# Layer-norm output turned by block DMAs and a Vector-engine transpose instead of TensorE, from the third batch on

A Trainium2 kernel in raw Bass, reviewed for correctness before it was run.

## The reference

~~~python
import numpy as np
import jax
import jax.numpy as jnp
def _softmax(x, axis=-1):
    return jax.nn.softmax(x, axis=axis)
def _gelu(x):
    return jax.nn.gelu(x, approximate=True)
def _silu(x):
    return jax.nn.silu(x)
def _sigmoid(x):
    return jax.nn.sigmoid(x)
def _layernorm(x, axis=-1, eps=1e-05):
    m = jnp.mean(x, axis=axis, keepdims=True)
    v = jnp.var(x, axis=axis, keepdims=True)
    return (x - m) / jnp.sqrt(v + eps)
def _scatter_add(tgt, idx, src, axis=0):
    return tgt.at[idx].add(src)
def _segment_sum(src, seg, n):
    return jax.ops.segment_sum(src, seg, n)
kernel_name = 'mk_sandwich_d1_jaxref_r8_1482c4'
def setup_inputs(seed: int=0):
    np.random.seed(seed)
    _w = jnp.asarray
    def _L0_attn_setup():
        import jax, jax.numpy as jnp
        import numpy as np
        B, N, E = (2, 256, 256)
        H, D = (16, 128)
        BASE = 10000.0
        def rope(t, offset=0):
            d = t.shape[-1]
            pos = jnp.arange(t.shape[1], dtype=jnp.float32) + offset
            inv = BASE ** (-jnp.arange(0, d, 2, dtype=jnp.float32) / d)
            ang = pos[:, None] * inv[None, :]
            cos = jnp.cos(ang)[None, :, None, :]
            sin = jnp.sin(ang)[None, :, None, :]
            t1, t2 = (t[..., :d // 2], t[..., d // 2:])
            return jnp.concatenate([t1 * cos - t2 * sin, t2 * cos + t1 * sin], axis=-1)
        key = jax.random.key(seed)
        ks = jax.random.split(key, 6)
        s = lambda k, shape, fan: jax.random.normal(k, shape, jnp.float32) / np.sqrt(fan)
        return {'x': jax.random.normal(ks[0], (B, N, E), jnp.float32), 'Wq': s(ks[1], (H * D, E), E), 'Wkv': s(ks[2], (2 * D, E), E), 'Wkvh': s(ks[3], (2 * H, E), E), 'Wg': s(ks[4], (2 * H, E), E), 'Wout': s(ks[5], (E, H * D), H * D)}
    _L0_attn_in = _L0_attn_setup()
    def _L0_ffn_setup():
        import jax, jax.numpy as jnp
        import numpy as np
        GROUP_SIZE = 64
        def ternary_quant(w_fp32, g=GROUP_SIZE):
            w = w_fp32.astype(jnp.bfloat16)
            w_g = w.reshape(-1, g)
            scale = jnp.clip(jnp.mean(jnp.abs(w_g), axis=-1, keepdims=True), 1e-08, None)
            q = jnp.clip(jnp.round(w_g / scale), -1, 1)
            w_hat = (q * scale).reshape(w.shape)
            return w + jax.lax.stop_gradient(w_hat - w)
        def rms_norm(x):
            eps = jnp.finfo(x.dtype).eps.astype(jnp.float32)
            xf = x.astype(jnp.float32)
            inv = jax.lax.rsqrt(jnp.mean(xf * xf, axis=-1, keepdims=True) + eps)
            return (xf * inv).astype(x.dtype)
        key = jax.random.key(seed)
        k1, k2, k3 = jax.random.split(key, 3)
        B, S, D = (2, 256, 256)
        H = 4 * D
        x = jax.random.normal(k1, (B, S, D), dtype=jnp.float32).astype(jnp.bfloat16)
        w_gate_up = jax.random.normal(k2, (2 * H, D), dtype=jnp.float32) * 0.02
        w_proj = jax.random.normal(k3, (D, H), dtype=jnp.float32) * 0.02
        return {'x': x, 'w_gate_up': w_gate_up, 'w_proj': w_proj}
    _L0_ffn_in = _L0_ffn_setup()
    _d = {'L0_attn_x': _L0_attn_in['x'], 'L0_attn_Wq': _L0_attn_in['Wq'], 'L0_attn_Wkv': _L0_attn_in['Wkv'], 'L0_attn_Wkvh': _L0_attn_in['Wkvh'], 'L0_attn_Wg': _L0_attn_in['Wg'], 'L0_attn_Wout': _L0_attn_in['Wout'], 'L0_ffn_w_gate_up': _L0_ffn_in['w_gate_up'], 'L0_ffn_w_proj': _L0_ffn_in['w_proj']}
    _x0 = _d['L0_attn_x']
    _d['L0_attn_x'] = jax.random.normal(jax.random.fold_in(jax.random.key(seed), 1), (16, 256, 256), dtype=_x0.dtype)
    del _x0
    return _d
def reference(L0_attn_x, L0_attn_Wq, L0_attn_Wkv, L0_attn_Wkvh, L0_attn_Wg, L0_attn_Wout, L0_ffn_w_gate_up, L0_ffn_w_proj):
    def _L0_attn_ref(x, Wq, Wkv, Wkvh, Wg, Wout):
        import jax, jax.numpy as jnp
        import numpy as np
        B, N, E = (2, 256, 256)
        H, D = (16, 128)
        BASE = 10000.0
        def rope(t, offset=0):
            d = t.shape[-1]
            pos = jnp.arange(t.shape[1], dtype=jnp.float32) + offset
            inv = BASE ** (-jnp.arange(0, d, 2, dtype=jnp.float32) / d)
            ang = pos[:, None] * inv[None, :]
            cos = jnp.cos(ang)[None, :, None, :]
            sin = jnp.sin(ang)[None, :, None, :]
            t1, t2 = (t[..., :d // 2], t[..., d // 2:])
            return jnp.concatenate([t1 * cos - t2 * sin, t2 * cos + t1 * sin], axis=-1)
        b, n, _ = x.shape
        q = (x @ Wq.T).reshape(b, n, H, D)
        kv = x @ Wkv.T
        kv_head = x @ Wkvh.T
        g = x @ Wg.T
        log_f = jnp.concatenate([jnp.zeros((b, 1, 2 * H), jnp.float32), jax.nn.log_sigmoid(g)], axis=1)
        log_f_cumsum = jnp.cumsum(log_f, axis=1)[:, :-1]
        kv_head = kv_head * jnp.exp(log_f_cumsum)
        kv_head = jnp.cumsum(kv_head, axis=1)
        kp, vp = (kv[..., :D], kv[..., D:])
        kh, vh = (kv_head[..., :H], kv_head[..., H:])
        k = jnp.einsum('bnd,bnh->bnhd', kp, kh)
        v = jnp.einsum('bnd,bnh->bnhd', vp, vh)
        q = rope(q)
        k = rope(k)
        scale = 1.0 / np.sqrt(D)
        scores = jnp.einsum('bnhd,bmhd->bhnm', q, k) * scale
        mask = jnp.tril(jnp.ones((n, n), bool))
        scores = jnp.where(mask[None, None], scores, -jnp.inf)
        p = jax.nn.softmax(scores, axis=-1)
        o = jnp.einsum('bhnm,bmhd->bnhd', p, v).reshape(b, n, H * D)
        return o @ Wout.T
    def _L0_ffn_ref(x, w_gate_up, w_proj):
        import jax, jax.numpy as jnp
        import numpy as np
        GROUP_SIZE = 64
        def ternary_quant(w_fp32, g=GROUP_SIZE):
            w = w_fp32.astype(jnp.bfloat16)
            w_g = w.reshape(-1, g)
            scale = jnp.clip(jnp.mean(jnp.abs(w_g), axis=-1, keepdims=True), 1e-08, None)
            q = jnp.clip(jnp.round(w_g / scale), -1, 1)
            w_hat = (q * scale).reshape(w.shape)
            return w + jax.lax.stop_gradient(w_hat - w)
        def rms_norm(x):
            eps = jnp.finfo(x.dtype).eps.astype(jnp.float32)
            xf = x.astype(jnp.float32)
            inv = jax.lax.rsqrt(jnp.mean(xf * xf, axis=-1, keepdims=True) + eps)
            return (xf * inv).astype(x.dtype)
        wq_gu = ternary_quant(w_gate_up)
        gu = jnp.einsum('bsd,hd->bsh', x, wq_gu)
        gate, up = jnp.split(gu, 2, axis=-1)
        h = jax.nn.silu(gate) * up
        hn = rms_norm(h)
        wq_p = ternary_quant(w_proj)
        return jnp.einsum('bsh,dh->bsd', hn, wq_p)
    x = L0_attn_x
    x = x + _layernorm(_L0_attn_ref(_layernorm(x, axis=-1), L0_attn_Wq, L0_attn_Wkv, L0_attn_Wkvh, L0_attn_Wg, L0_attn_Wout), axis=-1)
    x = x + _layernorm(_L0_ffn_ref(_layernorm(x, axis=-1), L0_ffn_w_gate_up, L0_ffn_w_proj), axis=-1)
    return x
_drawn_inputs = setup_inputs
def setup_inputs(seed=0):
    import zlib
    import numpy as np
    out = dict(_drawn_inputs(seed))
    spreads = {}
    factors = {}
    for name, (base, spread) in spreads.items():
        noise = np.random.default_rng([zlib.crc32(name.encode()), seed]).standard_normal(out[name].shape)
        drawn = base * np.exp(spread * noise) if base else spread * noise
        out[name] = jnp.asarray(drawn.astype(out[name].dtype))
    for name, factor in factors.items():
        out[name] = (out[name] * factor).astype(out[name].dtype)
    return out
~~~

## The kernel before

This version passed the check below.

Parts that the change does not touch are left out, as marked.

~~~python
from contextlib import ExitStack
import numpy as np
import concourse.bass as bass
from concourse import mybir
F32 = mybir.dt.float32
F32R = mybir.dt.float32r
BF16 = mybir.dt.bfloat16
ACT = mybir.ActivationFunctionType
ALU = mybir.AluOpType
AX = mybir.AxisListType
P = 128
BATCH, N, E = 16, 256, 256
H, D = 16, 128
FF = 4 * E
GROUP = 64
LN_EPS = 1e-5
RMS_EPS = float(np.finfo(np.float32).eps)
ROPE_BASE = 10000.0
NT = N // P
ET = E // P
TILES = BATCH * NT
HP = 2
PAIRS = H // HP
STEPS = BATCH * PAIRS
FT = FF // P
MASKED = -1e30
ARENA = 15360
LAG = dict(project=0, cos=0, swap=0, key=0, rope=1, score=1, softmax=2, turn=3, value=4, out=5)
DRAIN = LAG["out"] + 3
VH_STEP = 1
FRONT = dict(turn=0, split=0, split_lo=1, keys=1, gates=2, gates_one=2, key_swap=2, key_cos=3, key_sin=3, key_rope=4,
             decay_a=3, decay_b=4, coef=5, weigh=5, sum=5, store=6, made=5, taken=5, turned=6, values_hi=7, values_lo=7, vh=7)
AHEAD = dict(stats_a=3, stats_b=4, invert=5, norm_a=6, norm_b=7)
FIRST = dict(stats_a=0, stats_b=0, invert=0, norm_a=1, norm_b=1, turn=2, split=2, split_lo=3, keys=3, gates=4,
             gates_one=4, key_swap=4, key_cos=5, key_sin=6, key_rope=6, decay_a=5, decay_b=6, coef=6, weigh=6, sum=6,
             store=6, values=6, values_hi=7, values_lo=7, vh_late=7)
TAIL = dict(copy=5, stats=7, invert=9, norm_a=11, norm_b=12, add=14)
TAIL_LAST = dict(copy=5, stats=6, invert=6, norm_a=7, norm_b=7, add=7)
FLAG = dict(stats=0, norm=1, turn=1, up=2, sum=3, down=3, z=3, out=4)
FDRAIN = FLAG["out"]
FLEAD = 8
UNIT0 = dict(stats=-4, invert=-3, norm_a=-2, norm_b=-1, turn=0, split=0, split_lo=1, up=PAIRS + 1, multiply=PAIRS + 2)
FSTART = PAIRS + 1
FC = 2
WSTEP = dict(cast=5, sum=6, scale=7, above=9, below=10, decide=14, sign=16, change=17, finish=18, turn=23, copy=23,
             store_chunk=23, next_load=13)
CHUNKS = 6
ROUND = 2 * PAIRS
ROWS_STEP = 1
KH_LEAD = 2
PLACE_DVE = {PAIRS - 6: 0, PAIRS - 4: 1, PAIRS - 2: 2, PAIRS: 3}
PLACE_POOL = {PAIRS: 4, PAIRS + 1: 5}
def sandwich_kernel(nc, x, wq, wkv, wkvh, wg, wout, wgu, wproj, rope, out):
    ctx = ExitStack()
    with ctx:
        def sb(name, shape, dt=F32):
            return ctx.enter_context(nc.sbuf_tensor(name, shape, dt))
        def sem(name):
            return ctx.enter_context(nc.semaphore(name))
        X = sb("X", [P, TILES, E])
        wq_hi = sb("wq_hi", [P, ET, H, D], F32R)
        wq_lo = sb("wq_lo", [P, ET, H, D], F32R)
        wkv_hi = sb("wkv_hi", [P, ET, 2 * D], F32R)
        wkv_lo = sb("wkv_lo", [P, ET, 2 * D], F32R)
        whg_hi = sb("whg_hi", [P, ET, P], F32R)
        whg_lo = sb("whg_lo", [P, ET, P], F32R)
        wo_hi = sb("wo_hi", [P, H, E], F32R)
        wo_lo = sb("wo_lo", [P, H, E], F32R)
        tables = sb("tables", [P, 4, N])
        ident = sb("ident", [P, P])
        ident_bf = sb("ident_bf", [P, P], BF16)
        mask = sb("mask", [P, HP * P])
        ones = sb("ones", [P, 1])
        minus_half = sb("minus_half", [P, NT])
        eps = sb("eps", [P, 1])
        cosq, sinq, cosk, sink = (tables[:, i, :] for i in range(4))
        xt_hi = [sb(f"xt_hi{i}", [P, ET, N], F32R) for i in range(2)]
        xt_lo = [sb(f"xt_lo{i}", [P, ET, N], F32R) for i in range(2)]
        vals_hi = [sb(f"vals_hi{i}", [P, NT, D], F32R) for i in range(2)]
        vals_lo = [sb(f"vals_lo{i}", [P, NT, D], F32R) for i in range(2)]
        vh_col = [sb(f"vh_col{i}", [P, NT, 2 * H]) for i in range(2)]
        o_hi_all = sb("o_hi", [P, 2, HP, N], F32R)
        o_lo_all = sb("o_lo", [P, 2, HP, N], F32R)
        o_hi = [o_hi_all[:, i, :, :] for i in range(2)]
        o_lo = [o_lo_all[:, i, :, :] for i in range(2)]
        spare = sb("spare", [P, 2 * NT * E])
        pt_split = sb("pt_split", [P, 2, 2, 6 * P], F32R)
        pt_hi, pt_lo = ([pt_split[:, j, i, :] for i in range(2)] for j in range(2))
        arena = sb("arena", [P, ARENA])
        used = [0]
        def carve(*shape):
# ... lines 92 to 107 left out
        T = [carve(HP, 3 * P) for _ in range(2)]
# ... lines 109 to 130 left out
        QF = 4
# ... lines 132 to 175 left out
        z_agg = small3[:, 30:34].rearrange("p (t a) -> p t a", a=2)
        z_rstd = small3[:, 34:36]
        z_floor = [small3[:, 36 + 2 * i:38 + 2 * i] for i in range(2)]
        x2_minus, x2_bias = small3[:, 40:42], small3[:, 42:44]
        z_minus, z_bias = small3[:, 44:46], small3[:, 46:48]
        minus_one = small3[:, 48:50]
        rows_dram = nc.dram_tensor("w_rows", [CHUNKS + 1, P, FF], F32, kind="Internal").ap()
        tern_dram = nc.dram_tensor("w_tern_t", [CHUNKS, P, FF // 2], F32, kind="Internal").ap()
        kh_dram = nc.dram_tensor("kh_rows", [BATCH, H, N], F32, kind="Internal").ap()
        psum = ctx.enter_context(nc.psum_tensor("psum", [P, 8, 512], F32))
        bank = [psum[:, i, :] for i in range(8)]
        Q_BANK, O_BANK, Y_BANK, F_BANK = bank[0], bank[5], bank[6], bank[7]
        S_BANK, PT_BANK = bank[1:3], bank[3:5]
        Z_BANK = [bank[4], bank[6]]
        heads = lambda ap, n: ap.rearrange("p (h n) -> p h n", n=n)
        consts = sem("consts")
        zeroed = sem("zeroed")
        tables_in = sem("tables_in")
        x_first, x_second, x_half, x_rest = (sem(f"x_{k}") for k in ("first", "second", "half", "rest"))
        w_in = {k: sem(f"w_in_{k}") for k in ("q0", "q1", "kv", "hg", "o")}
        w_turned, w_hi_done, w_lo_done = sem("w_turned"), sem("w_hi_done"), sem("w_lo_done")
        ln1_stats, ln1_aggr, ln1_eps, ln1_inv, ln1_biased, ln1_done = (
            sem(f"ln1_{k}") for k in ("stats", "aggr", "eps", "inv", "biased", "done"))
        xt_turned, xt_hi_done, xt_lo_done = sem("xt_turned"), sem("xt_hi_done"), sem("xt_lo_done")
        kg_ready, k_swapped, k_cos_done, k_sin_done, k_ready = (
            sem(k) for k in ("kg_ready", "k_swapped", "k_cos_done", "k_sin_done", "k_ready"))
        gate_exp, gate_one, decay_done, coef_done, kvw_done, cum_done = (
            sem(k) for k in ("gate_exp", "gate_one", "decay_done", "coef_done", "kvw_done", "cum_done"))
        v_ready, v_hi_done, v_lo_done, vh_turned, vh_copied = (
            sem(k) for k in ("v_ready", "v_hi_done", "v_lo_done", "vh_turned", "vh_copied"))
        v_made, v_taken = sem("v_made"), sem("v_taken")
        kh_stored, kh_spread = sem("kh_stored"), sem("kh_spread")
        y_copied, ln2_stats, ln2_aggr, ln2_eps, ln2_inv, ln2_biased = (
            sem(k) for k in ("y_copied", "ln2_stats", "ln2_aggr", "ln2_eps", "ln2_inv", "ln2_biased"))
        ln2_done, x1_done = sem("ln2_done"), sem("x1_done")
        ln1_neg, ln2_neg = sem("ln1_neg"), sem("ln2_neg")
        last_lo_done = sem("last_lo_done")
        q_ready, q_swapped, q_cosined, q_sined, q_roped = (
            sem(k) for k in ("q_ready", "q_swapped", "q_cosined", "q_sined", "q_roped"))
        kh_in = [sem(f"kh_in{i}") for i in range(4)]
# ... lines 216 to 240 left out
        def pair_at(g0, s, lag):
# ... lines 242 to 244 left out
            return g, (s - lag) % PAIRS, s < lag
        def front_at(g0, s, stage):
            if g0 == 0 and FIRST.get(stage) == s:
                return PAIRS
# ... lines 249 to 260 left out
        def chunk_at(g0, s, stage):
            at = g0 + s - PAIRS - WSTEP[stage]
            if at % ROUND == 0 and 0 <= at < CHUNKS * ROUND:
                return PAIRS + at
        def chunks_turned(c0):
            return min(CHUNKS, max(0, (c0 - PAIRS - ROUND) // ROUND))
        def chunks_done(c0, of=1):
# ... lines 268 to 303 left out
        LATER, LATER_STEPS = 2 + QF // 2, (4, 7, 11, 15, 17, 18)
        FIRST_BANK = S_BANK[1]
# ... lines 306 to 327 left out
        def _(sp):
# ... lines 329 to 344 left out
            def address(value):
                return value if isinstance(value, int) else sp.snap(value)
            def store_kh(c0, par):
                row = kh_flat[bass.ds(address(c0 * (H * N // PAIRS)), H * N)]
                sp.wait_ge(cum_done, c0 + PAIRS)
                sp.dma_start(row.rearrange("(h n) -> h n", n=N), kv_cum[par][0:H, :]).then_inc(kh_stored, 16)
            def spread_kh(g0, p):
                g = g0 + p
                if isinstance(g, int) and not g < STEPS:
                    return
                row = kh_flat[bass.ds(address(g * (H * N // PAIRS)), HP * N)]
                at_least(sp, k_scaled, g - 3)
                if p % PAIRS == 0:
                    sp.wait_ge(kh_stored, g * (16 // PAIRS) + 16)
                elif is_first(g, -1):
                    sp.wait_ge(kh_stored, 16)
                sp.dma_start(kh_all[p % 4], row.rearrange("(h n) -> h n", n=N).partition_broadcast(P))\
                  .then_inc(kh_in[p % 4], 16)
            def batch(g0, par, steps):
                for s in range(steps):
                    if isinstance(g0, int) and g0 == STEPS - PAIRS and s == 0:
                        sp.wait_ge(wt_in, 16 + 16 * CHUNKS)
                        sp.wait_ge(wt_stored, 16 + 16 * CHUNKS)
                        for c in range(CHUNKS):
                            sp.dma_start(w_final[c], tern_dram[c]).then_inc(wt_back, 16)
                    c0 = front_at(g0, s, "store")
                    if c0 is not None:
                        store_kh(c0, 1 - par)
                    if not is_first(g0, s) and not is_first(g0, s - 1):
                        spread_kh(g0, s + KH_LEAD)
                    if isinstance(g0, int) and g0 == 0 and s >= ROWS_STEP and s < ROWS_STEP + CHUNKS:
                        c = min(1 + s - ROWS_STEP, CHUNKS - 1)
                        o, i_ = rows_dram[1 + s - ROWS_STEP], pr_rows[c - (CHUNKS - ET)] if c >= CHUNKS - ET else gu_rows[c]
                        if c < CHUNKS - ET:
                            o = o.rearrange("p (t e) -> p t e", e=E)
                        sp.dma_start(o, i_).then_inc(wt_rows, 16)
                    if isinstance(g0, int) and g0 == 0 and s == PAIRS - 1:
                        sp.wait_ge(w_turned, len(turns))
                        sp.dma_start(w_stage.rearrange("p (t e) -> p t e", e=E), gu_rows[0]).then_inc(wt_in, 16)
                        sp.dma_start(X[:, half:TILES, :], tile_rows[:, half:TILES, :]).then_inc(x_rest, 16)
                    c0 = chunk_at(g0, s, "next_load")
                    if c0 is not None:
                        rows = rows_flat[bass.ds(address(c0 * (P * FF // ROUND) + P * FF // 2), P * FF)]
                        sp.wait_ge(wt_rows, 16 * CHUNKS)
                        sp.dma_start(w_stage, rows.rearrange("(p f) -> p f", f=FF)).then_inc(wt_in, 16)
                    c0 = chunk_at(g0, s, "store_chunk")
                    if c0 is not None:
                        rows = tern_flat[bass.ds(address(c0 * (P * FF // 2 // ROUND) - P * FF // 4), P * FF // 2)]
                        sp.wait_ge(wt_copied, chunks_done(c0) + ROUND)
                        sp.dma_start(rows.rearrange("(p f) -> p f", f=FF // 2), w_turned_bf).then_inc(wt_stored, 16)
            store_kh(0, 0)
            for p in range(1, KH_LEAD + 2):
# ... lines 397 to 400 left out
            with sp.Fori(0, BATCH - 3, 2) as u:
                for i in range(2):
                    rows = out_rows[:, bass.ds(address((u + i) * NT), NT), :]
                    sp.wait_ge(res_done, u + i + 1)
                    sp.dma_start(rows, res[i]).then_inc(stored[i], 16)
            sp.wait_ge(res_done, BATCH - 1)
            sp.dma_start(out_rows[:, TILES - 2 * NT:TILES - NT, :], res[0]).then_inc(stored[0], 16)
            for t in range(NT):
                sp.wait_ge(*((tile_done, t + 1) if t < NT - 1 else (res_done, BATCH)))
                sp.dma_start(out_rows[:, TILES - NT + t, :], res[1][:, t, :]).then_inc(stored[1], 16)
            sp.wait_ge(stored[0], 16 * BATCH // 2)
            sp.wait_ge(stored[1], 16 * BATCH // 2 + 16)
        @block.gpsimd
        def _(pool):
# ... lines 415 to 427 left out
            def invert_x(c0):
# ... lines 429 to 436 left out
                pool.wait_ge(ln1_neg, c0 + PAIRS)
                nc.gpsimd.tensor_tensor(ln1_bias, ln1_minus, ln1_rstd, ALU.mult).then_inc(ln1_biased, PAIRS)
            def key_sin(c0):
                pool.wait_ge(k_swapped, c0 + PAIRS)
                nc.gpsimd.tensor_tensor(k_swap, k_swap, sink, ALU.mult).then_inc(k_sin_done, PAIRS)
            def key_rope(c0, par):
                pool.wait_ge(k_sin_done, c0 + PAIRS)
                pool.wait_ge(k_cos_done, c0 + PAIRS)
                at_least(pool, k_scaled, c0 - PAIRS)
                nc.gpsimd.tensor_tensor(keys[par], k_cos, k_swap, ALU.add).then_inc(k_ready, PAIRS)
            def invert_y(c0):
                pool.wait_ge(ln2_aggr, c0 + PAIRS)
# ... lines 449 to 456 left out
            def residual(c0):
                pool.wait_ge(ln2_done, c0 + 2 * PAIRS)
                xs = x_tiles(c0)
                nc.gpsimd.tensor_tensor(xs, xs, y_norm, ALU.add).then_inc(x1_done, PAIRS)
            def queries_sin(g0, s):
                at = pair_at(g0, s, LAG["rope"])
# ... lines 463 to 495 left out
            def weights_scale(g0, s):
                c0 = chunk_at(g0, s, "scale")
                if c0 is not None:
                    pool.wait_ge(wt_summed, chunks_done(c0))
                    nc.gpsimd.tensor_scalar(w_scale, w_sums, 1.0 / GROUP, 1e-8, ALU.mult, ALU.max).then_inc(wt_scaled, ROUND)
                    nc.gpsimd.tensor_scalar(w_half, w_sums, 0.5 / GROUP, 0.5e-8, ALU.mult, ALU.max)\
                        .then_inc(wt_scaled, ROUND)
                    nc.gpsimd.tensor_scalar(w_below, w_sums, -0.5 / GROUP, -0.5e-8, ALU.mult, ALU.min)\
                        .then_inc(wt_scaled, ROUND)
            def split_hidden(u, i, c):
                tiles = slice(c * FC, (c + 1) * FC)
# ... lines 507 to 613 left out
        def _(pe):
# ... lines 615 to 623 left out
            def turn_weight(i):
# ... lines 625 to 627 left out
                came = ("q0" if what[1] < QF else "q1") if kind == "q" else kind
                pe.wait_ge(w_in[came], 32 if kind == "hg" else 16)
                b = bank[b]
                if kind == "kv":
# ... lines 632 to 639 left out
                else:
                    blocks = [(b[:, (j * ET + t) * P:(j * ET + t + 1) * P],
                               stage_o[:, t, (what[1] + j) * D:(what[1] + j + 1) * D])
                              for j in range(2) for t in range(ET)]
                for o, i_ in blocks:
                    n = i_.shape[0]
                    last = nc.tensor.transpose(o, i_, ident[0:n, 0:n])
                last.then_inc(w_turned, 1)
            def turn_x(c0, par):
                at_least(pe, vh_copied, c0)
                if c0 == 0:
                    for t in range(NT):
                        pe.wait_ge(ln1_done, (t + 1) * (PAIRS // NT))
                        for k in range(ET):
                            last = nc.tensor.transpose(FIRST_BANK[:, k * N + t * P:k * N + (t + 1) * P],
                                                       xn[:, t, k * P:(k + 1) * P], ident[:, :])
                    last.then_inc(xt_turned, PAIRS)
                    return
                pe.wait_ge(ln1_done, c0 + PAIRS)
                if chunks_turned(c0):
                    pe.wait_ge(wt_copied, ROUND + ROUND * chunks_turned(c0))
                for k in range(ET):
                    for t in range(NT):
                        last = nc.tensor.transpose(F_BANK[:, k * N + t * P:k * N + (t + 1) * P],
                                                   xn[:, t, k * P:(k + 1) * P], ident[:, :])
                last.then_inc(xt_turned, PAIRS)
            def project_keys(c0, par):
                pe.wait_ge(xt_lo_done, c0 + PAIRS)
                xs = [(xt_hi[par][:, k, :], xt_lo[par][:, k, :]) for k in range(ET)]
                three_passes(F_BANK[:, 0:N], [(wkv_hi[:, k, 0:D], wkv_lo[:, k, 0:D], *xs[k]) for k in range(ET)])
                three_passes(F_BANK[:, N:2 * N], [(whg_hi[:, k, :], whg_lo[:, k, :], *xs[k]) for k in range(ET)])\
                    .then_inc(kg_ready, PAIRS)
            def first_keys():
                halves = ((F_BANK[:, 0:N], wkv_hi, wkv_lo, slice(0, D)), (F_BANK[:, N:2 * N], whg_hi, whg_lo, slice(0, P)))
                pe.wait_ge(w_lo_done, 2)
                pe.wait_ge(xt_hi_done, PAIRS)
# ... lines 676 to 708 left out
            def turn_vh(c0, par):
                pe.wait_ge(cum_done, c0 + PAIRS)
                pe.wait_ge(v_lo_done, c0 + PAIRS)
                for t in range(NT):
                    last = nc.tensor.transpose(F_BANK[:, t * 2 * H:(t + 1) * 2 * H], kv_cum[par][0:2 * H, t * P:(t + 1) * P],
# ... lines 714 to 736 left out
            def score(g0, par, s):
                at = pair_at(g0, s, LAG["score"])
                if at:
# ... lines 740 to 743 left out
                    if is_first(g0, g):
                        pe.wait_ge(v_lo_done, PAIRS)
                    for j in range(HP):
                        sj = S_BANK[j]
# ... lines 748 to 750 left out
                        nc.tensor.matmul(sj[:, 2 * P:3 * P], q[:, j, 0:P], kt[:, j, 0:P], start=False, stop=True,
                                         skip_group_check=True).then_inc(s_ready, 1)
            def turn(g0, par, s):
                at = pair_at(g0, s, LAG["turn"])
                if at:
# ... lines 756 to 766 left out
            def value(g0, par, s):
                at = pair_at(g0, s, LAG["value"])
                if at:
# ... lines 770 to 772 left out
                    if p == 0:
                        pe.wait_ge(v_lo_done, (g0 - PAIRS if back else g0) + PAIRS)
                    if isinstance(g0, int) and g == 0:
                        pe.wait_ge(w_lo_done, last_turn[5])
# ... lines 777 to 799 left out
            def weights_turn(g0, s):
                c0 = chunk_at(g0, s, "turn")
                if c0 is not None:
                    b = F_BANK.bitcast(BF16)
                    pe.wait_ge(wt_done, chunks_done(c0))
                    pe.wait_ge(vh_copied, g0 + ROUND)
                    for a in range(FF // P):
                        last = nc.tensor.transpose(b[:, a * P:(a + 1) * P], w_tern[:, a * P:(a + 1) * P], ident_bf[:, :])
                    last.then_inc(wt_turned, ROUND)
            def up(u, i, c):
                if c == 0:
# ... lines 811 to 829 left out
            def turn_x2(u, i):
                pe.wait_ge(x2_norm, u * NT + NT)
                at_least(pe, x2_lo_done, u)
                if u == 0:
                    pe.wait_ge(vh_copied, STEPS)
                for k in range(ET):
                    for t in range(NT):
# ... lines 837 to 885 left out
            def batch(g0, par, steps):
                for s in range(steps):
# ... lines 888 to 900 left out
                    if c0 is not None:
                        turn_vh(c0, 1 - par)
                    c0 = front_at(g0, s, "keys")
                    if c0 is not None:
                        project_keys(c0, 1 - par)
                    weights_turn(g0, s)
                    if is_first(g0, s):
                        turn_weight(3)
                        project_values(0, 0)
                    if not is_first(g0, s - 3):
                        for i in later_turns(g0, s):
                            turn_weight(i)
                    if is_first(g0, s):
                        pe.wait_ge(q_swapped, 1)
                        keep_busy(Q_BANK, 3)
                        spread_first()
                    c0 = front_at(g0, s, "turn")
                    if c0 is not None:
                        turn_x(c0, 1 - par)
                    c0 = front_at(g0, s, "values")
                    if c0 is not None:
                        project_values(c0, 1 - par)
                    c0 = front_at(g0, s, "made")
                    if c0 is not None:
                        make_values(c0, 1 - par)
                    c0 = front_at(g0, s, "turned")
                    if c0 is not None:
                        turn_values(c0, 1 - par)
                    if first_unit_at(g0, s, "turn"):
                        turn_x2(0, 0)
                    project_out(g0, par, s)
                    if first_unit_at(g0, s, "up"):
                        up(0, 0, 0)
# ... lines 934 to 942 left out
            first_keys()
            over_batches(pe, batch)
            over_units(pe, step)
        @block.scalar
        def _(act):
            def weight_hi(i):
                what, hi, _, b, _ = turns[i]
                o, view = turn_target(what, hi)
                act.wait_ge(w_turned, i + 1)
                nc.scalar.activation(o, view(bank[b]), ACT.Copy).then_inc(w_hi_done, 1)
            def norm_x(c0, tiles):
                xs = x_tiles(c0)
                act.wait_ge(ln1_biased, c0 + PAIRS)
                at_least(act, xt_turned, c0)
                for t in tiles:
                    nc.scalar.activation(xn[:, t, :], xs[:, t, :], ACT.Identity, bias=ln1_bias[:, t:t + 1],
                                         scale=ln1_rstd[:, t:t + 1]).then_inc(ln1_done, PAIRS // NT)
            def norm_y(c0, tiles):
                act.wait_ge(ln2_biased, c0 + PAIRS)
                act.wait_ge(x1_done, c0 + PAIRS)
                for t in tiles:
                    nc.scalar.activation(y_norm[:, t, :], y_sb[:, t, :], ACT.Identity, bias=ln2_bias[:, t:t + 1],
                                         scale=ln2_rstd[:, t:t + 1]).then_inc(ln2_done, PAIRS // NT)
            def split_x(c0, par):
                act.wait_ge(xt_turned, c0 + PAIRS)
                at_least(act, q_ready, c0 - PAIRS)
                nc.scalar.activation(xt_hi[par][:, :, :].rearrange("p k n -> p (k n)"), F_BANK if c0 else FIRST_BANK, ACT.Copy)\
                    .then_inc(xt_hi_done, PAIRS)
            def swap_keys(c0):
                act.wait_ge(gate_one, c0 + PAIRS)
                at_least(act, k_ready, c0)
                nc.scalar.activation(k_swap[0:D // 2, :], F_BANK[D // 2:D, 0:N], ACT.Copy).then_inc(k_swapped, PAIRS // 2)
                nc.scalar.activation(k_swap[D // 2:D, :], F_BANK[0:D // 2, 0:N], ACT.Copy).then_inc(k_swapped, PAIRS // 2)
            def gates(c0):
                act.wait_ge(kg_ready, c0 + PAIRS)
                nc.scalar.activation(F_BANK[2 * H:4 * H, N:2 * N], F_BANK[2 * H:4 * H, N:2 * N], ACT.Exp, scale=-1.0)\
# ... lines 979 to 993 left out
            def swap(g0, s):
                at = pair_at(g0, s, LAG["swap"])
                if at:
# ... lines 997 to 1001 left out
                    nc.scalar.activation(flat[0:half, :], Q_BANK[half:D, :], ACT.Copy)
                    nc.scalar.activation(flat[half:D, :], Q_BANK[0:half, :], ACT.Copy).then_inc(q_swapped, 1)
            def exponent(g0, s):
                at = pair_at(g0, s, LAG["softmax"])
# ... lines 1006 to 1016 left out
            def split_pt(g0, par, s):
                at = pair_at(g0, s, LAG["turn"])
                if at:
# ... lines 1020 to 1022 left out
                    if p == 0:
                        act.wait_ge(vh_copied, (g0 - PAIRS if back else g0) + PAIRS)
                    for j in range(HP):
                        h, b = H + p * HP + j, PT_BANK[j]
# ... lines 1027 to 1037 left out
            def weights_cast(g0, s):
                c0 = chunk_at(g0, s, "cast")
                if c0 is not None:
                    act.wait_ge(wt_in, chunks_done(c0))
                    at_least(act, wt_done, chunks_done(c0) - ROUND)
                    nc.scalar.activation(w_bf, w_stage, ACT.Copy).then_inc(wt_cast, ROUND)
            def weights_copy(g0, s):
                c0 = chunk_at(g0, s, "copy")
                if c0 is not None:
                    act.wait_ge(wt_turned, chunks_done(c0))
                    nc.scalar.activation(w_turned_bf.bitcast(BF16), F_BANK.bitcast(BF16), ACT.Copy).then_inc(wt_copied, ROUND)
            def first_silu(g0, s):
                if isinstance(g0, int) and g0 + s == STEPS + 1:
# ... lines 1051 to 1065 left out
            def norm_x2(u, i, tiles=range(NT)):
                act.wait_ge(x2_biased, u + 1)
                at_least(act, x2_turned, u - 1)
                if u == 0:
                    act.wait_ge(xt_turned, STEPS)
                for t in tiles:
                    nc.scalar.activation(x2_rows(u, i)[:, t, :], x_batch(u)[:, t, :], ACT.Identity, bias=x2_bias[:, t:t + 1],
# ... lines 1073 to 1179 left out
        def _(dve):
            nc.vector.memset(whg_hi[:, :, 4 * H:P].bitcast(F32), 0.0).then_inc(ln2_done, PAIRS)
            nc.vector.memset(whg_lo[:, :, 4 * H:P].bitcast(F32), 0.0).then_inc(x1_done, PAIRS)
            nc.vector.memset(small[:, 94:96], 0.0).then_inc(kh_in[0], 16)
            nc.vector.memset(ones[:, :], 1.0).then_inc(wt_copied, ROUND)
            nc.vector.memset(gate_mark, 0.0).then_inc(wt_stored, 16)
            def weight_lo(i):
                what, hi, lo, b, _ = turns[i]
                o, view = turn_target(what, lo)
                dve.wait_ge(w_hi_done, i + 1)
                nc.vector.tensor_tensor(o, view(bank[b]), turn_target(what, hi)[0].bitcast(F32), ALU.subtract)\
                    .then_inc(w_lo_done, 1)
            def stats_x(c0, tiles):
                xs = x_tiles(c0)
                if c0 == 2 * PAIRS:
                    dve.wait_ge(x_half, 16)
                if c0 == STEPS // 2:
                    dve.wait_ge(x_rest, 16)
                for t in tiles:
                    nc.vector.bn_stats(ln1_stat[:, t, :], xs[:, t, :]).then_inc(ln1_stats, PAIRS // NT)
            def gather_x(c0):
                dve.wait_ge(ln1_stats, c0 + PAIRS)
                for t in range(NT):
                    nc.vector.bn_aggr(ln1_agg[:, t, :], ln1_stat[:, t, :]).then_inc(ln1_aggr, PAIRS // NT)
            def split_x(c0, par):
                dve.wait_ge(xt_hi_done, c0 + PAIRS)
                nc.vector.tensor_tensor(xt_lo[par][:, :, :].rearrange("p k n -> p (k n)"), F_BANK if c0 else FIRST_BANK,
                                        xt_hi[par][:, :, :].rearrange("p k n -> p (k n)").bitcast(F32), ALU.subtract)\
                    .then_inc(xt_lo_done, PAIRS)
            rows = slice(0, 2 * H)
            def keys_cos(c0):
                dve.wait_ge(k_swapped, c0 + PAIRS)
                dve.wait_ge(gate_exp, c0 + PAIRS)
                at_least(dve, k_ready, c0)
                nc.vector.tensor_tensor(k_cos, F_BANK[:, 0:N], cosk, ALU.mult).then_inc(k_cos_done, PAIRS)
            def gates_one(c0):
                dve.wait_ge(gate_exp, c0 + PAIRS)
                at_least(dve, decay_done, c0)
                nc.vector.tensor_scalar(gate_e[rows, :], F_BANK[2 * H:4 * H, N:2 * N], 1.0, None, ALU.add)\
                    .then_inc(gate_one, PAIRS)
            def decay_rows(c0):
                return F_BANK[2 * H:4 * H, N:2 * N] if c0 else S_BANK[0][2 * H:4 * H, 0:N]
            def decays(c0, half):
                tokens = slice(half * P, (half + 1) * P)
                dve.wait_ge(gate_one, c0 + PAIRS)
                if half == 0:
                    if c0 == 0:
                        dve.wait_ge(w_lo_done, 2)
                    else:
                        dve.wait_ge(k_swapped, c0 + PAIRS)
                nc.vector.reciprocal(decay_rows(c0)[:, tokens], gate_e[rows, tokens]).then_inc(decay_done, PAIRS // 2)
            def coefs(c0):
                dve.wait_ge(decay_done, c0 + PAIRS)
# ... lines 1233 to 1245 left out
            def values_lo(c0, par):
                dve.wait_ge(v_hi_done, c0 + PAIRS)
                nc.vector.tensor_tensor(vals_lo[par][:, :, :].rearrange("p t d -> p (t d)"), (F_BANK if c0 else FIRST_BANK)[:, 0:N],
                                        vals_hi[par][:, :, :].rearrange("p t d -> p (t d)").bitcast(F32), ALU.subtract)\
                    .then_inc(v_lo_done, PAIRS)
            def copy_vh(c0, par):
                dve.wait_ge(vh_turned, c0 + PAIRS)
# ... lines 1253 to 1255 left out
                nc.vector.tensor_copy(vh_col[par][:, :, :].rearrange("p t h -> p (t h)"), F_BANK[:, first:first + NT * 2 * H])\
                    .then_inc(vh_copied, PAIRS)
            def stats_y(c0):
                dve.wait_ge(y_copied, c0 + PAIRS)
# ... lines 1260 to 1319 left out
            def weights_sum(g0, s):
                c0 = chunk_at(g0, s, "sum")
                if c0 is not None:
                    dve.wait_ge(wt_cast, chunks_done(c0))
                    nc.vector.tensor_reduce(w_sums, heads(w_bf, GROUP), AX.X, ALU.add, apply_absolute_value=True)\
                        .then_inc(wt_summed, ROUND)
            def spread_groups(a):
                return a.unsqueeze(2).to_broadcast([P, FF // GROUP, GROUP])
            def weights_above(g0, s):
                c0 = chunk_at(g0, s, "above")
                if c0 is not None:
                    dve.wait_ge(wt_scaled, chunks_done(c0, 3))
                    nc.vector.tensor_tensor(heads(w_signs, GROUP), heads(w_bf, GROUP), spread_groups(w_half), ALU.is_gt)\
                        .then_inc(wt_above, ROUND)
            def weights_below(g0, s):
                c0 = chunk_at(g0, s, "below")
                if c0 is not None:
                    dve.wait_ge(wt_stored, chunks_done(c0))
                    nc.vector.tensor_tensor(heads(w_other, GROUP), heads(w_bf, GROUP), spread_groups(w_below), ALU.is_lt)\
                        .then_inc(wt_compared, ROUND)
            def weights_decide(g0, s):
                c0 = chunk_at(g0, s, "decide")
                if c0 is not None:
                    dve.wait_ge(wt_above, chunks_done(c0))
                    dve.wait_ge(wt_compared, chunks_done(c0))
                    nc.vector.tensor_tensor(w_signs, w_signs, w_other, ALU.subtract).then_inc(wt_decided, ROUND)
            def weights_sign(g0, s):
                c0 = chunk_at(g0, s, "sign")
                if c0 is not None:
                    dve.wait_ge(wt_decided, chunks_done(c0))
                    nc.vector.tensor_tensor(heads(w_signs, GROUP), heads(w_signs, GROUP), spread_groups(w_scale), ALU.mult)\
                        .then_inc(wt_signed, ROUND)
            def weights_change(g0, s):
                c0 = chunk_at(g0, s, "change")
                if c0 is not None:
                    dve.wait_ge(wt_signed, chunks_done(c0))
                    nc.vector.tensor_tensor(w_signs, w_signs, w_bf, ALU.subtract).then_inc(wt_changed, ROUND)
            def weights_finish(g0, s):
                c0 = chunk_at(g0, s, "finish")
                if c0 is not None:
                    dve.wait_ge(wt_changed, chunks_done(c0))
                    nc.vector.tensor_tensor(w_tern, w_bf, w_signs, ALU.add).then_inc(wt_done, ROUND)
            def place_up(g0, s):
                c = place_at(g0, s, PLACE_DVE)
# ... lines 1364 to 1404 left out
            def add_x(u, i, t):
# ... lines 1406 to 1408 left out
                nc.vector.tensor_tensor(res[i][:, t, :], zn[i][:, t, :], x_batch(u)[:, t, :], ALU.add)\
                    .then_inc(tile_done if t < NT - 1 else res_done, 1)
            def stats_z(u, i):
                dve.wait_ge(z_ready, u + 1)
# ... lines 1413 to 1457 left out
                if at:
                    add_squares(*at, 1)
                    multiply(*at, 3)
                    if last_unit(at[0]):
                        split_last(*at, 3)
                    add_squares(*at, 2)
            def batch(g0, par, steps):
                if isinstance(g0, int) and g0 == 0:
                    dve.wait_ge(x_second, 16)
                for s in range(steps):
                    weights_sum(g0, s)
                    weights_below(g0, s)
                    weights_decide(g0, s)
                    weights_sign(g0, s)
                    weights_finish(g0, s)
                    c0 = front_at(g0, s, "split_lo")
                    if c0 is not None:
                        split_x(c0, 1 - par)
                    if first_unit_at(g0, s, "split_lo"):
                        split_x2(0, 0)
                    c0 = front_at(g0, s, "key_cos")
                    if c0 is not None:
                        keys_cos(c0)
                    for half, stage in enumerate(("decay_a", "decay_b")):
                        c0 = front_at(g0, s, stage)
                        if c0 is not None:
                            decays(c0, half)
                    c0 = front_at(g0, s, "coef")
                    if c0 is not None:
                        coefs(c0)
                    c0 = tail_at(g0, s, "stats")
# ... lines 1489 to 1574 left out
_INS = ["L0_attn_x", "L0_attn_Wq", "L0_attn_Wkv", "L0_attn_Wkvh", "L0_attn_Wg", "L0_attn_Wout", "L0_ffn_w_gate_up",
        "L0_ffn_w_proj"]
def kernel(**inputs):
# ... lines 1578 to 1582 left out
    args = [nc.dram_tensor(name, a.shape, F32, kind="ExternalInput").ap() for name, a in arrays.items()]
    out = nc.dram_tensor("out", (BATCH, N, E), F32, kind="ExternalOutput").ap()
# ... lines 1585 to 1587 left out
~~~

## The change

The change takes the per-batch transpose of the normalised activations off TensorE. ScalarE writes `xn` in a blocked column order, SP copies four 32-partition blocks into a new buffer `moved`, and one VectorE 32×32-block transpose puts the result into `F_BANK` in the layout the splits already expect. Batches 0 and 1 keep the TensorE path. `norm_b` moves one step earlier so that the copies can be issued at step 7 of the batch before the one that turns them.

~~~diff
--- before.py
+++ after.py
@@ -27,11 +27,11 @@
 ARENA = 15360
 LAG = dict(project=0, cos=0, swap=0, key=0, rope=1, score=1, softmax=2, turn=3, value=4, out=5)
 DRAIN = LAG["out"] + 3
 VH_STEP = 1
-FRONT = dict(turn=0, split=0, split_lo=1, keys=1, gates=2, gates_one=2, key_swap=2, key_cos=3, key_sin=3, key_rope=4,
+FRONT = dict(move=-1, turn=0, split=0, split_lo=1, keys=1, gates=2, gates_one=2, key_swap=2, key_cos=3, key_sin=3, key_rope=4,
              decay_a=3, decay_b=4, coef=5, weigh=5, sum=5, store=6, made=5, taken=5, turned=6, values_hi=7, values_lo=7, vh=7)
-AHEAD = dict(stats_a=3, stats_b=4, invert=5, norm_a=6, norm_b=7)
+AHEAD = dict(stats_a=3, stats_b=4, invert=5, norm_a=6, norm_b=6, move=7)
 FIRST = dict(stats_a=0, stats_b=0, invert=0, norm_a=1, norm_b=1, turn=2, split=2, split_lo=3, keys=3, gates=4,
              gates_one=4, key_swap=4, key_cos=5, key_sin=6, key_rope=6, decay_a=5, decay_b=6, coef=6, weigh=6, sum=6,
              store=6, values=6, values_hi=7, values_lo=7, vh_late=7)
 TAIL = dict(copy=5, stats=7, invert=9, norm_a=11, norm_b=12, add=14)
@@ -72,8 +72,9 @@
         mask = sb("mask", [P, HP * P])
         ones = sb("ones", [P, 1])
         minus_half = sb("minus_half", [P, NT])
         eps = sb("eps", [P, 1])
+        moved = sb("moved", [P, NT * E])
         cosq, sinq, cosk, sink = (tables[:, i, :] for i in range(4))
         xt_hi = [sb(f"xt_hi{i}", [P, ET, N], F32R) for i in range(2)]
         xt_lo = [sb(f"xt_lo{i}", [P, ET, N], F32R) for i in range(2)]
         vals_hi = [sb(f"vals_hi{i}", [P, NT, D], F32R) for i in range(2)]
@@ -187,8 +188,12 @@
         Q_BANK, O_BANK, Y_BANK, F_BANK = bank[0], bank[5], bank[6], bank[7]
         S_BANK, PT_BANK = bank[1:3], bank[3:5]
         Z_BANK = [bank[4], bank[6]]
         heads = lambda ap, n: ap.rearrange("p (h n) -> p h n", n=n)
+        by_rows = lambda rows, t: rows.rearrange("p t e -> p (t e)").rearrange("p (b k t c) -> p t k b c", b=4, k=ET, t=NT)[:, t]
+        by_blocks = lambda x_tile: x_tile.rearrange("p (k b c) -> p k b c", k=ET, b=4)
+        moved_in = moved[:, :].rearrange("p (a g c) -> p g a c", a=4, c=P // 4)
+        turned_out = F_BANK.rearrange("p (g q a) -> p g a q", a=4, q=P // 4)
         consts = sem("consts")
         zeroed = sem("zeroed")
         tables_in = sem("tables_in")
         x_first, x_second, x_half, x_rest = (sem(f"x_{k}") for k in ("first", "second", "half", "rest"))
@@ -196,8 +201,9 @@
         w_turned, w_hi_done, w_lo_done = sem("w_turned"), sem("w_hi_done"), sem("w_lo_done")
         ln1_stats, ln1_aggr, ln1_eps, ln1_inv, ln1_biased, ln1_done = (
             sem(f"ln1_{k}") for k in ("stats", "aggr", "eps", "inv", "biased", "done"))
         xt_turned, xt_hi_done, xt_lo_done = sem("xt_turned"), sem("xt_hi_done"), sem("xt_lo_done")
+        x_moved = sem("x_moved")
         kg_ready, k_swapped, k_cos_done, k_sin_done, k_ready = (
             sem(k) for k in ("kg_ready", "k_swapped", "k_cos_done", "k_sin_done", "k_ready"))
         gate_exp, gate_one, decay_done, coef_done, kvw_done, cum_done = (
             sem(k) for k in ("gate_exp", "gate_one", "decay_done", "coef_done", "kvw_done", "cum_done"))
@@ -359,8 +365,13 @@
                 elif is_first(g, -1):
                     sp.wait_ge(kh_stored, 16)
                 sp.dma_start(kh_all[p % 4], row.rearrange("(h n) -> h n", n=N).partition_broadcast(P))\
                   .then_inc(kh_in[p % 4], 16)
+            def spread_blocks(rows, landed):
+                flat = rows.rearrange("p t e -> p (t e)")
+                for b in range(4):
+                    sp.dma_start(moved[b * 32:(b + 1) * 32, :].rearrange("q (a g) -> q a g", a=4),
+                                 flat[:, b * P:(b + 1) * P]).then_inc(landed, 16)
             def batch(g0, par, steps):
                 for s in range(steps):
                     if isinstance(g0, int) and g0 == STEPS - PAIRS and s == 0:
                         sp.wait_ge(wt_in, 16 + 16 * CHUNKS)
@@ -371,8 +382,13 @@
                     if c0 is not None:
                         store_kh(c0, 1 - par)
                     if not is_first(g0, s) and not is_first(g0, s - 1):
                         spread_kh(g0, s + KH_LEAD)
+                    c0 = front_at(g0, s, "move")
+                    if c0 is not None:
+                        sp.wait_ge(ln1_done, c0 + PAIRS)
+                        at_least(sp, xt_turned, c0)
+                        spread_blocks(xn, x_moved)
                     if isinstance(g0, int) and g0 == 0 and s >= ROWS_STEP and s < ROWS_STEP + CHUNKS:
                         c = min(1 + s - ROWS_STEP, CHUNKS - 1)
                         o, i_ = rows_dram[1 + s - ROWS_STEP], pr_rows[c - (CHUNKS - ET)] if c >= CHUNKS - ET else gu_rows[c]
                         if c < CHUNKS - ET:
@@ -655,10 +671,8 @@
                                                        xn[:, t, k * P:(k + 1) * P], ident[:, :])
                     last.then_inc(xt_turned, PAIRS)
                     return
                 pe.wait_ge(ln1_done, c0 + PAIRS)
-                if chunks_turned(c0):
-                    pe.wait_ge(wt_copied, ROUND + ROUND * chunks_turned(c0))
                 for k in range(ET):
                     for t in range(NT):
                         last = nc.tensor.transpose(F_BANK[:, k * N + t * P:k * N + (t + 1) * P],
                                                    xn[:, t, k * P:(k + 1) * P], ident[:, :])
@@ -914,9 +928,9 @@
                         pe.wait_ge(q_swapped, 1)
                         keep_busy(Q_BANK, 3)
                         spread_first()
                     c0 = front_at(g0, s, "turn")
-                    if c0 is not None:
+                    if c0 == PAIRS:
                         turn_x(c0, 1 - par)
                     c0 = front_at(g0, s, "values")
                     if c0 is not None:
                         project_values(c0, 1 - par)
@@ -954,9 +968,10 @@
                 xs = x_tiles(c0)
                 act.wait_ge(ln1_biased, c0 + PAIRS)
                 at_least(act, xt_turned, c0)
                 for t in tiles:
-                    nc.scalar.activation(xn[:, t, :], xs[:, t, :], ACT.Identity, bias=ln1_bias[:, t:t + 1],
+                    o, i_ = (xn[:, t, :], xs[:, t, :]) if c0 < 2 * PAIRS else (by_rows(xn, t), by_blocks(xs[:, t, :]))
+                    nc.scalar.activation(o, i_, ACT.Identity, bias=ln1_bias[:, t:t + 1],
                                          scale=ln1_rstd[:, t:t + 1]).then_inc(ln1_done, PAIRS // NT)
             def norm_y(c0, tiles):
                 act.wait_ge(ln2_biased, c0 + PAIRS)
                 act.wait_ge(x1_done, c0 + PAIRS)
@@ -1200,8 +1215,15 @@
             def gather_x(c0):
                 dve.wait_ge(ln1_stats, c0 + PAIRS)
                 for t in range(NT):
                     nc.vector.bn_aggr(ln1_agg[:, t, :], ln1_stat[:, t, :]).then_inc(ln1_aggr, PAIRS // NT)
+            def turn_x(c0):
+                dve.wait_ge(x_moved, (c0 // PAIRS - 1) * 64)
+                dve.wait_ge(vh_copied, c0)
+                dve.wait_ge(v_lo_done, c0)
+                if chunks_turned(c0):
+                    dve.wait_ge(wt_copied, ROUND + ROUND * chunks_turned(c0))
+                nc.vector.transpose(turned_out, moved_in).then_inc(xt_turned, PAIRS)
             def split_x(c0, par):
                 dve.wait_ge(xt_hi_done, c0 + PAIRS)
                 nc.vector.tensor_tensor(xt_lo[par][:, :, :].rearrange("p k n -> p (k n)"), F_BANK if c0 else FIRST_BANK,
                                         xt_hi[par][:, :, :].rearrange("p k n -> p (k n)").bitcast(F32), ALU.subtract)\
@@ -1469,8 +1491,11 @@
                     weights_below(g0, s)
                     weights_decide(g0, s)
                     weights_sign(g0, s)
                     weights_finish(g0, s)
+                    c0 = front_at(g0, s, "turn")
+                    if c0 is not None and c0 > PAIRS:
+                        turn_x(c0)
                     c0 = front_at(g0, s, "split_lo")
                     if c0 is not None:
                         split_x(c0, 1 - par)
                     if first_unit_at(g0, s, "split_lo"):
~~~

## The check

The check is the build for the chip, then a run in the instruction-level simulator with its race detector on. The run must end, and the outputs must be finite and agree with the reference within bounds. The ways it can end:

A. it passes
B. a data race: two accesses to the same memory (SBUF, PSUM or DRAM) that nothing orders, a PSUM bank conflict among them
C. a semaphore race: a wait that different increments can meet, or an increment or clear that is not ordered with a wait and can change what the wait sees
D. deadlock or hang: instructions wait on each other for ever, whether the build finds the cycle, the simulator stops, or the run times out
E. NaN or inf turns up in an output or on the way
F. wrong values: finite, but they differ from the reference by more than the check allows
G. a read of memory that was never written or still holds another tile's data, or an access out of bounds
H. the build refuses the kernel: no space, an operand or instruction that the hardware rules do not allow, or a check of the builder such as low-precision accumulation
I. the chip stops the program with an error

## The review, before the run

**Layout.** This is the largest risk, so it is worked through by index.
- `by_rows` puts x[t·128+p, k·128+b·32+c] at `xn` column b·128+k·64+t·32+c.
- `spread_blocks` pairs a [32, 4, 128] destination with a [128, 128] source. In element order p = 4q+a, so moved[32b+q, 128a+j] = xn[4q+a, 128b+j].
- `moved_in` splits j into g = 2k+t and c. The block transpose sends (partition 32b+q, column c) to (partition 32b+c, column q).
- `turned_out` writes column 128g+4q+a, which is k·N + t·P + token. That is the column the TensorE version used, on partition 32b+c, which is the feature within k. The layout is right.
- `c0 < 2 * PAIRS` in `norm_x` matches `c0 == PAIRS` on TensorE and `c0 > PAIRS` on VectorE.

**`x_moved`.** Four DMAs give 64 per batch. The wait `(c0 // PAIRS - 1) * 64` is 64 for batch 2 and 896 for batch 15. The next four DMAs are issued only after `at_least(sp, xt_turned, c0)`, which follows the previous transpose. No later increment can therefore fill an earlier wait.

**`xt_turned`.** TensorE raises it twice and VectorE afterwards. VectorE's first increment follows `x_moved`, whose DMAs follow SP's wait for 2·PAIRS, so the two writers are ordered. The total is still STEPS, which `norm_x2` waits for.

**`xn` and `moved`.** SP waits `ln1_done, c0 + PAIRS`; two activations add 4 each. ScalarE rewrites `xn` after `at_least(act, xt_turned, c0)`, and the transpose behind that count has already waited for the DMA reads. `moved` is rewritten only after its reader finished. The four DMAs cover all 128 partitions and 512 columns, so nothing unwritten is read.

**`F_BANK`.**
- VectorE waits `vh_copied` and `v_lo_done` at c0. The chain from keys through gates, decays and values to `turn_vh` and `copy_vh` closes every earlier access. That is the chain at c0 = 16; later turns have `turn_values` in place of `turn_vh`.
- Weight chunk k is turned at g0 = 24+16k, s = 7. The next `turn_x` has c0 = 40+16k, and `chunks_turned` gives k+1, so `wt_copied` covers ScalarE's read.
- TensorE no longer waits there itself. Its next write, `project_keys`, waits `xt_lo_done`, which follows the transpose and both splits.
- A 4-byte VectorE write to PSUM is legal by the Trainium skill's "PSUM — Partial Sum Buffer".

**Deadlock.**
- VectorE at step 0 waits on SP's step 7, which waits on ScalarE's step 6 of the same earlier batch. None of these needs VectorE's new step 0.
- `copy_vh` must precede `turn_x` on VectorE. `FRONT` has `vh=7` and `FIRST` has `vh_late=7`, which puts that copy into step 7.
- At g0 = 0, s = 7, the move comes before the `w_turned` wait and needs only `norm_x(2 * PAIRS)` at step 6.

**Space.** The allocations shown total about 204.3 KiB per partition. `moved` adds 2 KiB against roughly 208 KiB usable. It fits if the omitted lines only carve from the arena.

**Numerics.** A transpose and a copy change no bits.

**Doubtful.**
- The least trusted place is `sp.dma_start(moved[...].rearrange("q (a g) -> q a g", a=4), flat[...])`. Its shapes differ while its element counts agree, and every other visible DMA appears to match shapes. A strict builder would refuse it.
- Leaving the source unsplit is still the sound form. The skill's "DMA: Bandwidth & Descriptors" says an SBUF pattern that steps partitions in a later dimension is mis-addressed.
- `nc.vector.transpose` takes three free dimensions and a PSUM output. As a stream of 32-element blocks this is well formed, but no visible line uses it already.
- Most of the body of `front_at` is not shown. `move=-1` in `FRONT` can never equal a step, and `AHEAD` gives 7. A test such as `stage in FRONT` at g0 = 0 could lose the first move and hang VectorE.

Chances: A 66%, B 5%, C 2%, D 6%, E 1%, F 6%, G 2%, H 11%, I 1%.

Forecast: A

## The result

The version passed the check.

## An earlier try

An earlier version of this change failed with a data race:

~~~text
RaceCondition: Single-core race (core 0)
WRITE(psum) without proper synchronization with prior op READ(psum) which is DVE instruction #164, but this WRITE is only synchronized with DVE instructions through #147.
Prior Instruction I-16186 : DVE TensorCopy out=[dt.float32@vh_col1_set:[[64, 128], [1, 64]]] in=[dt.float32@psum_set+3584:[[4096, 128], [1, 64]]]  update:S[vh_copied]+=8
Current Instruction I-16188 : DVE StreamTranspose out=[dt.float32@psum_set+3584:[[4096, 128], [128, 4], [1, 4], [4, 32]]] in=[dt.float32@moved_set:[[512, 128], [32, 4], [128, 4], [1, 32]]]  update:S[xt_turned]+=8
~~~

From that version to this one:

~~~diff
--- before.py
+++ after.py
@@ -1212,18 +1212,20 @@
                     dve.wait_ge(x_rest, 16)
                 for t in tiles:
                     nc.vector.bn_stats(ln1_stat[:, t, :], xs[:, t, :]).then_inc(ln1_stats, PAIRS // NT)
             def gather_x(c0):
                 dve.wait_ge(ln1_stats, c0 + PAIRS)
                 for t in range(NT):
                     nc.vector.bn_aggr(ln1_agg[:, t, :], ln1_stat[:, t, :]).then_inc(ln1_aggr, PAIRS // NT)
             def turn_x(c0):
                 dve.wait_ge(x_moved, (c0 // PAIRS - 1) * 64)
+                dve.wait_ge(vh_copied, c0)
+                dve.wait_ge(v_lo_done, c0)
                 if chunks_turned(c0):
                     dve.wait_ge(wt_copied, ROUND + ROUND * chunks_turned(c0))
                 nc.vector.transpose(turned_out, moved_in).then_inc(xt_turned, PAIRS)
             def split_x(c0, par):
                 dve.wait_ge(xt_hi_done, c0 + PAIRS)
                 nc.vector.tensor_tensor(xt_lo[par][:, :, :].rearrange("p k n -> p (k n)"), F_BANK if c0 else FIRST_BANK,
                                         xt_hi[par][:, :, :].rearrange("p k n -> p (k n)").bitcast(F32), ALU.subtract)\
                     .then_inc(xt_lo_done, PAIRS)
             rows = slice(0, 2 * H)
~~~

## Which parts matter

Each of these was run through the same check:

- the change without its part at lines 375 to 660 (from `if isinstance(g0, int) and g0 == 0 and s >= ROWS_STEP and s < ROWS_STE`) of the kernel before: deadlocked ("DeadlockException: Deadlock detected! / simulate(): machine quiescent with 6 timeline(s) still parked — deadlock: /   core 0 I-12090: parked on SemWait { wait: SyncWait { sync_type: semaphore, id: 158, ant_name: Some("q_cosined"), wait_mode: sem_ge_imm, wait_value: Some(9), wait_reg: None }, receive_overhead_ns: 4 }")
- the change without its part at lines 1204 to 1473 (from `def split_x(c0, par):`) of the kernel before: deadlocked ("DeadlockException: Deadlock detected! / simulate(): machine quiescent with 30 timeline(s) still parked — deadlock: /   core 0 I-105: parked on SemWait { wait: SyncWait { sync_type: semaphore, id: 165, ant_name: Some("k_scaled"), wait_mode: sem_ge_imm, wait_value: Some(10), wait_reg: None }, receive_overhead_ns: 0 }")

## Why

The place an earlier try settles is `F_BANK` between `copy_vh` and the new transpose, both on VectorE. `copy_vh` reads the bank with `nc.vector.tensor_copy(vh_col[par]...` and raises `vh_copied`. `turn_x` then overwrites the whole bank.

The earlier version had no `vh_copied` wait in `turn_x`. The race detector reported the StreamTranspose write at `psum_set+3584`, which is 7 × 512 and so bank 7, against the TensorCopy read of its first 64 columns. The write was "only synchronized with DVE instructions through #147", while the read was DVE instruction #164. Program order on one engine did not count.

The version that passes adds `dve.wait_ge(vh_copied, c0)` and `dve.wait_ge(v_lo_done, c0)`. For batch 2, c0 is 16. With 8 per batch, only the copy for batch 1 brings `vh_copied` to 16. A wait for 8 would be met by batch 0 and leave that copy unordered (not run). Whether the `v_lo_done` wait is needed is not settled. The race names only the `vh_copied` pair, and for batch 2's turn TensorE's `turn_vh` already waits on `v_lo_done` before the copy can run, so there the second wait may be redundant.

**The DMAs and their count.** Four DMAs of 16 give 64 per batch. `(c0 // PAIRS - 1) * 64` asks for 64 at batch 2 and 896 = 14 × 64 at batch 15.

- One run left out the part that holds SP's `move` block, and it deadlocked. In code order, VectorE's `turn_x` stands near the head of step 0, and its first line waits on `x_moved`. Nothing else shown raises that semaphore, so VectorE stays there.
- The quoted waiter wants `q_cosined` 9. The line that raises it is left out. The value fits the first pair of the second batch, on VectorE behind `turn_x`, but that is an inference.
- That run also put back TensorE's `wt_copied` wait. TensorE now turns only `c0 == PAIRS` and the first batch, where `chunks_turned` is 0, so that wait was already idle.

**The hand-over of `xt_turned`.** Another run left out VectorE's `turn_x` and its call, and it deadlocked too. TensorE raises the semaphore to 16 and stops. ScalarE's `split_x` for c0 = 16 waits for 24, which nobody then supplies. The quoted waiter, `k_scaled` 10, is consistent with `at_least(sp, k_scaled, g - 3)` at g = 13, but `at_least` itself is left out.

**`xn` and `moved`.** SP issues the copies only after `sp.wait_ge(ln1_done, c0 + PAIRS)` and `at_least(sp, xt_turned, c0)`. The second wait keeps new blocks from landing in `moved` under the previous transpose, and keeps new increments from meeting an old `x_moved` wait. ScalarE rewrites `xn` behind `at_least(act, xt_turned, c0)`. For batch 3 and later, the transpose that supplies that count waited for the DMA reads of `xn`; for batch 2 it is TensorE's, which read `xn` itself. Dropping that second wait alone may open neither hazard, since `norm_x` has `at_least(act, xt_turned, c0)` ahead of the activations that raise the `ln1_done` SP waits for (not run).

**Weight chunks.** `weights_turn` and `weights_copy` also use `F_BANK`. The wait on `wt_copied` moved from TensorE to VectorE, the new writer. Leaving it on TensorE alone, where it is idle, would have left no wait in the lines shown that orders ScalarE's read before the new write (not run).

**Layout.** The tool message prints the transpose's patterns: input steps 32, 128, 1 with counts 4, 4, 32, and output steps 128, 1, 4 with counts 4, 4, 32. Column 128a + 32g + c therefore goes to 128g + 4q + a, where q is the partition within its block. This matches `spread_blocks`, which places token 4q + a on partition q at column group a. A swap of `a` and `q` in `turned_out` would permute tokens without any race (not run). The pass shows the values agree.

## On a chip

The Trainium skill's VectorE page lists the VectorE transpose in 32×32 blocks with an SBUF destination and times it in bf16, and its PSUM page allows 4-byte VectorE writes; an fp32 transpose into PSUM through a stepped output pattern is not measured on either page. The DMA whose two sides differ in shape keeps partitions in dim 0 on both, as the skill's DMA page demands, but nothing shown runs it on a chip.

## The review in hindsight

The forecast was right, and the deciding step was "VectorE waits `vh_copied` and `v_lo_done` at c0", set against every earlier access to `F_BANK`. The `xt_turned` and `x_moved` counts also hold, and both left-out runs fit them.

That wait is also what makes the next sentence hold: "The chain from keys through gates, decays and values to `turn_vh` and `copy_vh` closes every earlier access." The chain up to `copy_vh` is the same in the earlier version, which raced. It ends in a VectorE read followed by a VectorE write, and the wait in `turn_x` closes that last link. The review did not say that program order on one engine is not enough, although the earlier race shows that as the reason for the `vh_copied` line.

It also gave its least trust to the DMA shapes. The one earlier try on record failed in the bank's same-engine reuse. The two `wait_ge` lines on semaphores that VectorE itself raises were a sign in the code that this was the tight spot.

## What to carry to other kernels

When work moves from one engine to another, list every earlier access to its destination again, including those of the new engine itself. The earlier try shows the race detector rejecting a VectorE write to PSUM after a VectorE read with only program order between them. Check that the awaited value is one that cannot be reached before the last earlier access is complete. Give the new writer the waits that guarded the old one, keep those that the old engine's remaining work needs, and count that the shared semaphore still gets its full total from both writers together.
